# A change to a kernel

A Trainium2 kernel in raw Bass. Each change is traced through the code before it is run; then its result is given, and at the end why.

## The inputs

The reference program's inputs, by name, type and shape:

~~~text
x: float32 [16, 224, 512]
ctx_1024: float32 [16, 750, 512]
L0_attn_wq: float32 [512, 512]
L0_attn_aq: float32 [16, 512]
L0_attn_bq: float32 [512, 16]
L0_attn_wk: float32 [512, 512]
L0_attn_ak: float32 [16, 512]
L0_attn_bk: float32 [512, 16]
L0_attn_wv: float32 [512, 512]
L0_attn_av: float32 [16, 512]
L0_attn_bv: float32 [512, 16]
L0_attn_wo: float32 [512, 512]
L0_attn_ao: float32 [16, 512]
L0_attn_bo: float32 [512, 16]
L0_xattn_sa_wq: float32 [512, 512]
L0_xattn_sa_bq: float32 [512]
L0_xattn_sa_wk: float32 [512, 512]
L0_xattn_sa_bk: float32 [512]
L0_xattn_sa_wv: float32 [512, 512]
L0_xattn_sa_bv: float32 [512]
L0_xattn_ln1_g: float32 [512]
L0_xattn_ln1_b: float32 [512]
L0_xattn_ca_wq: float32 [512, 512]
L0_xattn_ca_bq: float32 [512]
L0_xattn_ca_wk: float32 [512, 512]
L0_xattn_ca_bk: float32 [512]
L0_xattn_ca_wv: float32 [512, 512]
L0_xattn_ca_bv: float32 [512]
L0_xattn_ln2_g: float32 [512]
L0_xattn_ln2_b: float32 [512]
L0_xattn_fc1_w: float32 [512, 2048]
L0_xattn_fc1_b: float32 [2048]
L0_xattn_fc2_w: float32 [2048, 512]
L0_xattn_fc2_b: float32 [512]
L0_xattn_ln3_g: float32 [512]
L0_xattn_ln3_b: float32 [512]
L0_ffn_w1: float32 [2048, 512]
L0_ffn_b1: float32 [2048]
L0_ffn_w2: float32 [512, 2048]
L0_ffn_b2: float32 [512]
~~~

## The kernel

This version passes the check below. Parts that the changes do not touch are left out, as marked.

~~~python
from contextlib import ExitStack
import math
import concourse.bass as bass
from concourse import mybir
ALU = mybir.AluOpType
ACT = mybir.ActivationFunctionType
AX = mybir.AxisListType
F32 = mybir.dt.float32
F16 = mybir.dt.float16
BF16 = mybir.dt.bfloat16
P = 128
D = 512
DC = D // P
T = 224
# ... lines 15 to 17 left out
TILES = (0, T - P)
# ... lines 19 to 36 left out
ORDERS = {
    "causal": (("S1 E1 M0 M1 row S2 qka qkb S3 spill V0 residual stack M2 V1 v0a M3 E0 V2 v0b S0 V3",
                 "E1 S1 row M0 S2 store qka M1 qkb v0a S3 V0 v0b V1 E0 M2 spill ot0 stack S0 V2 ot1 M3 V3",
                 "E1 S1 S2 x0 M0 V0 qka S3 V1 qkb M1 spill S0 E0 y0a y0b x1 M2 M3 V2 v0a v0b stack y1a y1b row V3",
                 "M0 norm load E1 S1 qka M1 S2 qkb V0 V1 M2 row E0 S3 M3 S0 v0a v0b V2 spill apply V3 stack"),
               (5, 3, 2, 1)),
    "self": (("M0 S1 residual S2 E1 qka M1 S3 qkb V0 spill V1 E0 M2 M3 row S0 V2 V3 v0a v0b stack",
                 "M0 norm row M1 S1 S2 S3 qka E1 qkb v0a V0 M2 spill M3 V1 E0 v0b V2 V3 stack apply S0",
                 "x0 S1 S2 M0 E1 qka qkb V0 S3 V1 M1 E0 v0a v0b spill x1 stack V2 V3 M2 M3 S0 row",
                 "S1 store load qka E1 M0 S2 M1 V0 qkb spill V1 M2 E0 S3 v0a v0b M3 S0 V2 row V3 stack"),
               (5, 3, 2, 1)),
    "cross": (("c4 E1 S2 k0a V0 V1 M0 k0b V2 M1 S3 q row M2 S4 V3 k1a M3 residual c5 S5 k1b M4 S6 V4 S7 S8 V5 v0a M5 "
                 "E0 S9 v0b V6 S10 spill V7 load M6 splitx S11 S0 V8 v1 S1 stack V9 M7 V10 V11",
                 "S2 k0a splitc0 E1 S3 k0b norm S4 V0 q k1a M0 k1b V1 M1 spill S5 apply x0 x1 stack V2 V3 V4 M2 "
# ... lines 51 to 54 left out
                 "M4 S9 V6 v0a M5 S10 S11 V7 V8 V9 spill M6 S0 v0b stack S1 V10 v1 store M7 V11"),
# ... lines 56 to 64 left out
class Batch:
# ... lines 66 to 70 left out
    def exists(self, total):
        return self.i is not None or 0 <= self.first < total
    def val(self, f):
        v = f(self.first)
        if self.i is None:
# ... lines 76 to 79 left out
    def number(self):
        return self.first if self.i is None else self.i * 2 + self.first
# ... lines 82 to 91 left out
class WeightSplit:
# ... lines 93 to 100 left out
    def sync(self, sp):
        for n, (src, _, _) in enumerate(self.pieces):
# ... lines 103 to 115 left out
    def scalar_start(self, act):
        for n, lora in enumerate(self.loras):
            for k in range(2):
                act.dma_start(self.ab[:, n, k, :], lora[k]).then_inc(self.ab_loaded, 16)
    def scalar(self, act):
        for n, (_, hi, _) in enumerate(self.pieces):
# ... lines 122 to 137 left out
class Preparation:
    def __init__(self, sem, small, pieces, memory, sums):
        self.pieces, self.sums_at = pieces, sums
        self.loaded, self.stored = [sem("loaded0"), sem("loaded1")], [sem("stored0"), sem("stored1")]
# ... lines 142 to 149 left out
        for k, (kind, *_) in enumerate(pieces):
# ... lines 151 to 153 left out
            counts[2 + k % 2] += {"split": 32, "round": 16}.get(kind, 0)
# ... lines 155 to 157 left out
    def worked(self, k):
# ... lines 159 to 162 left out
        return self.done, self.number(k, ("split", "round")) + 1
    def stored_through(self, sp, k):
        for place in range(2):
            last = max(j for j in range(k + 1) if j % 2 == place)
            sp.wait_ge(self.stored[place], self.stores[place][last // 2] + 32)
# ... lines 168 to 170 left out
        kind = self.pieces[m][0]
# ... lines 172 to 185 left out
    def store(self, pool, k):
        kind, place = self.pieces[k][0], k % 2
        pool.wait_ge(*self.worked(k))
        if kind == "split":
            for part, to in ((self.hi, self.pieces[k][2]), (self.lo, self.pieces[k][3])):
                pool.dma_start(to, part[:, place, :].rearrange("p (c n) -> p c n", c=2)).then_inc(self.stored[place], 16)
        else:
            pool.dma_start(self.pieces[k][3], self.hi[:, place, :].rearrange("p (c n) -> p c n", c=2)
                           ).then_inc(self.stored[place], 16)
    def all_stored(self, eng):
        for place in range(2):
            eng.wait_ge(self.stored[place], self.total_stored[place])
# ... lines 198 to 215 left out
    def gpsimd(self, pool, m):
# ... lines 217 to 223 left out
        wait(pool, self.stored[place], self.stores[place][k // 2])
        if self.pieces[k][0] == "split":
# ... lines 226 to 240 left out
        self.store(pool, k)
class Memory:
    def __init__(self, nc, st):
# ... lines 244 to 266 left out
        self.x_rows, self.x_res = sb("x_rows", [P, 2, 2, D]), sb("x_res", [P, 2, 2, D])
# ... lines 268 to 303 left out
class Jobs:
    def __init__(self):
        self.number, self.jobs = {}, []
        self.full_index, self.hi_index, self.free_index = {}, {}, {}
# ... lines 308 to 310 left out
    def add(self, layer, job, moved_out, split):
        self.take_bank(layer, job)
        self.full_index[job] = len(self.full_index)
        if moved_out:
            self.free_index[job] = len(self.free_index)
        if split:
# ... lines 317 to 324 left out
class Signals:
    def __init__(self, sem):
        self.x_rows_in = [sem("x_rows_in0"), sem("x_rows_in1")]
        self.x_res_in = [sem("x_res_in0"), sem("x_res_in1")]
        self.proj_full, self.proj_hi, self.proj_free = sem("proj_full"), sem("proj_hi"), sem("proj_free")
# ... lines 330 to 339 left out
        self.yn_done, self.stored = sem("yn_done"), sem("stored")
        self.w_in, self.z_done, self.res_done = sem("w_in"), sem("z_done"), sem("res_done")
        self.yg_done, self.y_done = sem("yg_done"), sem("y_done")
# ... lines 343 to 349 left out
class Attention:
    STACK_DMAS = 4
    def __init__(self, nc, signals, index, tag, mem, jobs, x_in, kv_in, x_out, w, biases, norm, before):
        self.index, self.tag, self.mem, self.jobs, self.before = index, tag, mem, jobs, before
        self.x_in, self.kv_in, self.x_out, self.w, self.biases, self.norm = x_in, kv_in, x_out, w, biases, norm
        self.NB = x_in.shape[0]
        self.b0, self.b_end = index * self.NB, (index + 1) * self.NB
        self.cross, self.causal = kv_in is not None, before is None
        self.has_wo = self.causal
# ... lines 359 to 370 left out
        self.tile0, self.pair0 = (0, 0) if before is None else (before.tile_end, before.pair_end)
        self.tile_end = self.tile0 + G * self.NB * self.QTILES
        self.pair_end = self.pair0 + G * self.NB * self.PAIRS
# ... lines 374 to 378 left out
        if biases is not None:
            self.b_cols, self.b_cols_done = sb(f"{tag}_b_cols", [P, 2, G]), s.b_cols_done
        self.x_rows_in, self.x_res_in, self.spilled, self.stacked, self.mrow_in = (
            s.x_rows_in, s.x_res_in, s.spilled, s.stacked, s.mrow_in)
        self.proj_full, self.proj_hi, self.proj_free = s.proj_full, s.proj_hi, s.proj_free
# ... lines 384 to 387 left out
        self.yn_done, self.stored = s.yn_done, s.stored
        self.w_in, self.z_done, self.res_done = s.w_in, s.z_done, s.res_done
        self.yg_done, self.y_done, self.v_bias_in, self.gain_in = s.yg_done, s.y_done, s.v_bias_in, s.gain_in
# ... lines 391 to 394 left out
        self.order = [line.split() for line in lines]
# ... lines 396 to 399 left out
        else:
            self.UNIT_JOBS, self.LAST_K, self.LAST_V = ["qk", "v0"], "qk", "v0"
            self.HALVED = ["qk", "v0", "y0", "y1"]
            self.IN_JOBS = ["x0", "x1"]
        self.OUT_JOBS = ["ot0", "ot1", "y0", "y1"] if self.has_wo else []
        self.UNSPLIT_JOBS = ["y0", "y1"] if self.cross else ["y0", "y1", "row"]
        self.ALL_JOBS = ([] if self.cross else self.IN_JOBS) + self.OUT_JOBS + self.UNIT_JOBS + ["row"]
        self.full_index, self.hi_index, self.free_index = jobs.full_index, jobs.hi_index, jobs.free_index
    def index_job(self, kind, b, g, n):
        if kind in self.ALL_JOBS and n != "first half":
            self.jobs.add(self, (kind, b, g), not self.by_scalar(kind), kind not in self.UNSPLIT_JOBS)
    def halves_of(self, kind, b, g):
        if kind in self.HALVED:
# ... lines 413 to 418 left out
        for kind in self.UNIT_JOBS:
# ... lines 420 to 433 left out
    def back(self, b, batches):
        return self if b - batches >= self.b0 else self.before
# ... lines 436 to 445 left out
    def released(self, kind, b, g):
        if self.by_scalar(kind):
            return self.proj_hi, self.hi_index[kind, b, g] + 1
        return self.proj_free, self.free_index[kind, b, g] + 1
# ... lines 450 to 460 left out
    def last_projected(self):
        return max(self.full_index[kind, self.b_end - 1, G - 1] + 1 for kind in self.UNIT_JOBS)
    def all_projected(self, b, g):
        return max(self.free_index[kind, b, g] + 1 for kind in self.UNIT_JOBS if kind[0] in "qk")
# ... lines 465 to 467 left out
        mem, KC, NCH, KT = self.mem, self.KC, self.NCH, self.KT
        if kind in ("x0", "x1"):
            k = int(kind[1])
            return mem.xt[:, b % 2, part, 2 * k:2 * k + 2, :], P, 2 * T, dict(c=2)
        if kind in ("ot0", "ot1"):
# ... lines 473 to 488 left out
    def source(self, kind, b, g, bank):
        _, parts, n, dims = self.destination(kind, b, g, 0)
        ps = self.mem.ps_proj[0:parts, bank, 0:n]
        if dims is None:
# ... lines 493 to 497 left out
        return S_X if kind[0] in "xo" else 1.0
    def parts_of(self, kind, b, g, bank):
        hi, lo, ps = self.destination(kind, b, g, 0)[0], self.destination(kind, b, g, 1)[0], self.source(kind, b, g, bank)
        if self.biases is None or kind[0] not in "qk":
            return [(hi, lo, ps, None)]
        if kind == "qk":
            return [(hi[:, i, :], lo[:, i, :], ps[:, i, :], self.b_cols[:, i, g:g + 1]) for i in range(2)]
        which = 0 if kind == "q" else 1
        return [(hi, lo, ps, self.b_cols[:, which, g:g + 1])]
    def o_view(self, g, c0, c1):
        return self.mem.o_raw[:, g % 2, :, :].rearrange("p t (h v) -> p t h v", h=GH)[:, :, :, c0:c1]
    def sync(self, sp, kind, b, g, n):
        mem, before = self.mem, self.before
        if kind == "load":
            if before is not None:
                sp.wait_ge(self.stored, 32 * (b - self.NB + 1))
            if b >= 2 and self.back(b, 2).cross:
                sp.wait_ge(self.x_split, b - 1 - self.b0)
            elif b >= 2:
                sp.wait_ge(self.proj_full, self.full_index["x1", b - 2, 0] + 1)
            for t, q0 in enumerate(TILES):
                rows, q0 = (T // 2, t * T // 2) if self.cross else (P, q0)
                sp.dma_start(mem.x_rows[0:rows, b % 2, t, :], self.x_in[b - self.b0, q0:q0 + rows, :]
                             ).then_inc(self.x_rows_in[b % 2], 16)
        elif kind == "load c":
            if b == self.b0:
                sp.wait_ge(self.rows_clear, 1)
            wait(sp, self.c_split, 3 * (b - self.b0 - 1) + n + 1 if b > self.b0 else 0)
            rows = self.kv_in[b - self.b0]
            if n < 2:
                two = rows[2 * n * P:(2 * n + 2) * P, :].rearrange("(c p) d -> p c d", p=P)
                sp.dma_start(mem.c_rows[:, 2 * n:2 * n + 2, :], two).then_inc(self.c_rows_in[n], 16)
            else:
                for c in (4, 5):
                    n_rows = min(P, self.KT - c * P)
                    sp.dma_start(mem.c_rows[0:n_rows, c, :], rows[c * P:c * P + n_rows, :]).then_inc(self.c_rows_in[n], 16)
        elif self.cross and kind in ("x0", "x1"):
            t = int(kind[1])
            if t == 0:
                sp.wait_ge(self.x_split, b - self.b0 + 1)
                sp.wait_ge(self.proj_full, self.back(b, 2).projected(b - 2))
            to = mem.xt[:, b % 2].rearrange("p i c t -> p (i c) t")
            sp.dma_start(to[:, :, t * T // 2:(t + 1) * T // 2], mem.x_parts[:, t].rearrange("p i d -> p (i d)"),
                         transpose=True).then_inc(self.xt_in[b % 2], 16)
        elif self.cross and kind in self.IN_JOBS:
            c = int(kind[1])
            if c == 0:
                sp.wait_ge(self.proj_full, before.full_index["x1", self.b0 - 2, 0] + 1 if b == self.b0 else
                           before.last_projected() if b == self.b0 + 1 else self.projected(b - 2))
            if c % 2 == 0:
                sp.wait_ge(self.c_split, 3 * (b - self.b0) + c // 2 + 1)
            n_rows = min(P, KT_PAD - c * P)
# ... lines 550 to 564 stand in the diff
            sp.dma_start(self.spill[g % 2], mem.proj[:, g % 2, 0:2 * T + 2 * self.KT]).then_inc(self.spilled[g % 2], 16)
        elif kind == "stack":
            sp.wait_ge(self.spilled[g % 2], 16 * ((G * b + g) // 2 + 1))
            width = T + self.KT
            heads, to = self.spill[g % 2].rearrange("(h d) n -> d h n", d=HD), self.stacks[self.place(b, g)]
            for r in range(2):
                sp.dma_start(to[(1 + r) * HD:(2 + r) * HD], heads[:, :, r * width:(r + 1) * width]
                             ).then_inc(self.stacked[g % 2], 16)
            sp.dma_start(to[0:HD, :, 0:T], heads[:, :, width:width + T]).then_inc(self.stacked[g % 2], 16)
            sp.dma_start(to[0:HD, :, T:], heads[:, :, T:width]).then_inc(self.stacked[g % 2], 16)
# ... lines 575 to 587 stand in the diff
        elif kind == "v bias in":
            if before.norm is not None:
                sp.wait_ge(self.res_done, before.NB)
            sp.dma_start(mem.v_bias[:, :], self.biases[:, 2 * D:3 * D].partition_broadcast(P)).then_inc(self.v_bias_in, 16)
        elif kind == "norm in":
            if before.norm is not None:
                sp.wait_ge(self.y_done, before.NB)
            sp.dma_start(mem.gain[:, :], self.norm[0].partition_broadcast(P)).then_inc(self.gain_in, 16)
            sp.dma_start(mem.shift[:, :], self.norm[1].partition_broadcast(P)).then_inc(self.gain_in, 16)
    def transposes(self, pe, bank, n, tiles):
        for rows, chunks, at in tiles:
            for c in range(chunks):
                k = rows.shape[0]
                last = pe.transpose(self.mem.ps_proj[:, bank, c * n + at:c * n + at + k],
                                    rows[:, c * P:(c + 1) * P], self.mem.ident[0:k, 0:k])
        return last
    def split_product(self, pe, out, left, right, halves=(0, 1)):
        for c in range(DC):
            if c // (DC // 2) in halves:
                for n, (i, j) in enumerate(((0, 0), (0, 1), (1, 0))):
                    mm = pe.matmul(out, left(i, c), right(j, c), start=c == 0 and n == 0,
                                   stop=c == DC - 1 and n == 2)
        return mm
    def project(self, pe, kind, b, g, bank, n, halves):
        mem, w, KC, KT = self.mem, self.w_part, self.KC, self.KT
        xt = mem.xt[:, b % 2]
        kvt = mem.ct[b % 2] if self.cross else xt
        if kind[0] == "v":
            c0, c1 = (0, min(4, self.NCH)) if kind == "v0" else (4, self.NCH)
            col = 2 * D + g * P
            wanted = range(c0, c1)
            if kind in self.HALVED:
                wanted = wanted[:len(wanted) // 2] if n == "first half" else wanted[len(wanted) // 2:]
            for c_ in wanted:
                out = mem.ps_proj[0:KC, bank, (c_ - c0) * P:(c_ - c0 + 1) * P]
                last = self.split_product(pe, out, lambda i, c: kvt[:, i, c, c_ * KC:(c_ + 1) * KC],
                                          lambda j, c: w[j][:, c, col:col + P])
            return last
        wanted = {"q": [(0, xt, 0, T, 0)], "k0": [(D, kvt, 0, KT // 2, 0)], "k1": [(D, kvt, KT // 2, KT // 2, 0)],
                  "qk": [(0, xt, 0, T, 0), (D, xt, 0, T, T)]}[kind]
        parts = halves
        if kind == "qk":
            wanted, parts = [wanted[i] for i in halves], (0, 1)
        for w0, rows, t0, nt, at in wanted:
            col = w0 + g * P
            out = mem.ps_proj[:, bank, at:at + nt]
            last = self.split_product(pe, out, lambda i, c: w[i][:, c, col:col + P],
                                      lambda j, c: rows[:, j, c, t0:t0 + nt], halves=parts)
        return last
    def tensor(self, pe, kind, b, g, n):
        mem, QTILES, HALF = self.mem, self.QTILES, self.HALF
        KC, KT, NCH = self.KC, self.KT, self.NCH
        if kind in self.ALL_JOBS:
            bank = self.jobs.bank(kind, b, g)
            halves = (0, 1) if kind not in self.HALVED else (0,) if n == "first half" else (1,)
            if 0 in halves:
                bank_released = self.jobs.bank_released(kind, b, g)
                if bank_released is not None:
                    pe.wait_ge(*bank_released)
            if kind in ("x0", "x1"):
# ... lines 648 to 650 left out
                last = self.transposes(pe, bank, T, [(mem.x_rows[:, b % 2, t, c0:c0 + 2 * P], 2, q0)
                                                     for t, q0 in enumerate(TILES)])
            elif kind in ("ot0", "ot1"):
                pe.wait_ge(self.o_done, self.no(b, G - 1, 1, 1))
                c0 = 2 * int(kind[2]) * P
                last = self.transposes(pe, bank, T, [(mem.o[:, b % 2, t, c0:c0 + 2 * P], 2, q0)
                                                     for t, q0 in enumerate(TILES)])
            elif kind == "row":
                pe.wait_ge(self.max_done, self.tile(b, g, QTILES))
                rows = self.MAX_ROWS
                for t, q0 in enumerate(self.MAX_TILES[0:2]):
                    last = pe.transpose(mem.ps_proj[0:GH, bank, q0:q0 + rows], self.mx[0:rows, self.place(b, g), t, :],
                                        mem.ident[0:rows, 0:rows])
            elif kind in ("y0", "y1"):
                if b == self.b0:
                    pe.wait_ge(self.first_weights.w_lo_done, 8)
                pe.wait_ge(self.proj_free, self.free_index["ot1", b, 0] + 1)
                q0 = TILES[int(kind[1])]
                last = self.split_product(pe, mem.ps_proj[:, bank, :], lambda i, c: mem.ot[:, i, c, q0:q0 + P],
# ... lines 670 to 681 left out
        elif kind == "max":
# ... lines 683 to 687 left out
            if self.cross:
                h, t = n // 2, n % 2
                for half in range(2):
                    last = pe.matmul(mem.ps_qk[:, half, 0:KT // 2], qs[0:96, h, TILES[t]:TILES[t] + P],
                                     ks[0:96, h, half * KT // 2:(half + 1) * KT // 2], start=True, stop=True)
            else:
# ... lines 694 to 698 left out
                for t, q0 in enumerate(self.MAX_TILES[0:2]):
                    last = pe.matmul(out[:, t, 0:keys[t]], qs[0:96, n, q0:q0 + rows], ks[0:96, n, 0:keys[t]],
                                     start=True, stop=not self.causal)
                    if self.causal:
                        last = pe.matmul(out[:, t, q0:q0 + rows], mem.mask_eye[:, 0:rows], mem.mask_q[:, 0:rows],
# ... lines 704 to 727 left out
        elif kind == "values":
# ... lines 729 to 731 left out
            if n == 0:
                pe.wait_ge(self.proj_free, self.free_index[self.LAST_V, b, g] + 1)
            pe.wait_ge(self.lo_done, self.pair(b, g, n + 1))
            h, c0 = n // (NCH // 2), 2 * (n % (NCH // 2))
            for c in (c0, c0 + 1):
                for t, q0 in enumerate(TILES):
                    at = (c - c0) * T + q0
# ... lines 739 to 743 left out
                    for k, (left, cols) in enumerate(both if c == 0 else both[::-1]):
# ... lines 745 to 749 left out
    def scalar(self, act, kind, b, g, n):
        mem, HALF = self.mem, self.HALF
        if n == "first half":
            return
        if kind in self.ALL_JOBS and self.by_scalar(kind):
# ... lines 755 to 758 left out
        elif kind in self.ALL_JOBS and kind not in self.UNSPLIT_JOBS:
# ... lines 760 to 762 left out
            for hi, _, ps, bias in self.parts_of(kind, b, g, self.jobs.bank(kind, b, g)):
                if bias is None:
# ... lines 765 to 783 left out
    def vector(self, dve, kind, b, g, n):
        mem, before = self.mem, self.before
        if n == "first half":
            return
        if kind in self.ALL_JOBS and not self.by_scalar(kind):
            bank = self.jobs.bank(kind, b, g)
            if kind[0] == "y":
                t = int(kind[1])
                dve.wait_ge(self.proj_full, self.full_index[kind, b, g] + 1)
                if t == 0:
                    wait(dve, self.yn_done, 2 * b)
                    dve.wait_ge(self.x_res_in[b % 2], 32 * (b // 2 + 1))
                dve.scalar_tensor_tensor(mem.z[:, t, :], mem.ps_proj[:, bank, :], 1.0 / S_STACK, mem.x_res[:, b % 2, t, :],
                                         ALU.mult, ALU.add).then_inc(self.proj_free, 1)
            elif kind == "row":
                dve.wait_ge(self.proj_full, self.full_index[kind, b, g] + 1)
                wait(dve, self.mrow_in[g % 2], 16 * ((G * b + g) // 2))
                dve.tensor_scalar(self.mrow[:, g % 2, :], mem.ps_proj[0:GH, bank, 0:T], -1.0 / S_QK, LIFT,
                                  ALU.mult, ALU.add).then_inc(self.proj_free, 1)
            else:
                dve.wait_ge(self.proj_hi, self.hi_index[kind, b, g] + 1)
                for hi, lo, ps, bias in self.parts_of(kind, b, g, bank):
                    if bias is None:
# ... lines 807 to 809 left out
                last.then_inc(self.proj_free, 1)
# ... lines 811 to 814 left out
                h, t = n // 2, n % 2
                dve.tensor_reduce(self.mx[:, at, t, h:h + 1], mem.ps_qk[:, :, 0:self.KT // 2], AX.XY, ALU.max
                                  ).then_inc(self.max_done, 1)
            else:
                rows = self.MAX_ROWS
                dve.tensor_reduce(self.mx[0:rows, at, :, n], mem.ps_qk[0:rows, n % 2, 0:2 * T].rearrange("p (t k) -> p t k", t=2),
                                  AX.X, ALU.max).then_inc(self.max_done, 1)
        elif kind == "scores":
            dve.wait_ge(self.exp_done, self.pair(b, g, n + 1))
            cols = slice(0, self.P_COLS)
            dve.tensor_tensor(mem.p_lo[0:self.KC, n % 4, cols], mem.ps_st[0:self.KC, self.st_bank(b, g, n), cols],
                              mem.p_hi[0:self.KC, n % 4, cols], ALU.subtract).then_inc(self.lo_done, 1)
        elif kind == "evacuate" and n == 1:
            dve.wait_ge(self.pv_evac, self.no(b, g, 2, 2))
            wait(dve, self.o_done, self.no(b, g, 1, -1))
            dve.reciprocal(mem.rden[:, g % 2, :, :].unsqueeze(3), self.o_view(g, HD, HD + 1)).then_inc(self.rden_done, 1)
        elif kind == "norm":
            if self.has_wo:
                dve.wait_ge(self.proj_free, self.free_index["y1", b, 0] + 1)
            else:
                dve.wait_ge(self.z_done, b - self.NB + 1)
            for t in range(2):
                dve.bn_stats(self.stats[:, t, :], mem.z[:, t, :]).then_inc(self.stats_done, 1)
            wait(dve, self.yn_done, 2 * b)
            dve.wait_ge(self.stats_done, 2 * b + 2)
            for t in range(2):
                dve.bn_aggr(self.mv[:, t, :], self.stats[:, t, :]).then_inc(self.mv_done, 1)
        elif kind == "set slot":
            if g >= 2:
                dve.wait_ge(self.pv_done, before.pair_end)
            elif g == 1 or n == 1:
                dve.wait_ge(self.proj_full, before.last_projected())
            if n == 0:
                dve.memset(self.ks(b, g)[96:97], S_QK).then_inc(self.slots_set, 1)
            else:
                dve.memset(self.vs(b, g)[:, :, :, HD:HD + 1], S_STACK).then_inc(self.slots_set, 1)
        elif kind == "clear rows":
            dve.memset(mem.c_rows[96:P, 5, :], 0.0).then_inc(self.rows_clear, 1)
        elif kind == "apply":
            dve.wait_ge(self.rstd_done, b + 1)
            if self.norm is None:
                wait(dve, self.stored, 32 * b)
            else:
                wait(dve, self.y_done, b - self.NB)
            for t in range(2):
                dve.tensor_scalar((mem.y if self.norm is None else mem.yn)[:, t, :], mem.z[:, t, :], self.mv[:, t, 0:1],
# ... lines 861 to 867 stand in the diff
            rows = mem.x_rows[0:T // 2, b % 2, :, :]
            pool.tensor_scalar(rows, rows, S_X, 1.0, ALU.mult, ALU.mult).then_inc(self.x_hi_done, 1)
            pool.wait_ge(self.x_hi_done, 2 * at + 1)
            pool.tensor_scalar(mem.x_parts[:, :, 0, :], rows, 1.0, 1.0, ALU.mult, ALU.mult).then_inc(self.x_hi_done, 1)
            pool.wait_ge(self.x_hi_done, 2 * at + 2)
            pool.tensor_tensor(mem.x_parts[:, :, 1, :], rows, mem.x_parts[:, :, 0, :], ALU.subtract
                               ).then_inc(self.x_split, 1)
        elif kind == "split c":
            chunks = slice(2 * n, 2 * n + 2)
            pool.wait_ge(self.c_rows_in[n], (16 if n < 2 else 32) * (at + 1))
            if at >= 1:
                pool.wait_ge(self.ct_in[(b - 1) % 2], 96 * ((at - 1) // 2 + 1))
            rows = mem.c_rows[:, chunks, :]
            pool.tensor_scalar(rows, rows, S_X, 1.0, ALU.mult, ALU.mult).then_inc(self.c_hi_done, 1)
            pool.wait_ge(self.c_hi_done, 6 * at + 2 * n + 1)
            pool.tensor_scalar(mem.c_parts[:, chunks, 0, :], rows, 1.0, 1.0, ALU.mult, ALU.mult).then_inc(self.c_hi_done, 1)
            pool.wait_ge(self.c_hi_done, 6 * at + 2 * n + 2)
            pool.tensor_tensor(mem.c_parts[:, chunks, 1, :], rows, mem.c_parts[:, chunks, 0, :], ALU.subtract
                               ).then_inc(self.c_split, 1)
        elif kind == "evacuate" and n == 1:
            u = G * b + g
            pool.wait_ge(self.pv_evac, self.no(b, g, 2, 2))
            wait(pool, self.o_done, u)
            pool.tensor_tensor(mem.o_sum[:, :, :, :], self.o_view(g, 0, HD), self.o_view(g, HD + 1, VW), ALU.add
                               ).then_inc(self.osum_done, 1)
            pool.wait_ge(self.osum_done, u + 1)
            pool.wait_ge(self.rden_done, u + 1)
            if g == 0 and b >= 2:
                if self.back(b, 2).has_wo:
                    pool.wait_ge(self.proj_full, self.full_index["ot1", b - 2, 0] + 1)
                else:
                    pool.wait_ge(self.z_done, b - 2 - self.NB + 1)
            out = mem.o[:, b % 2, :, g * P:(g + 1) * P].rearrange("p t (h d) -> p t h d", h=GH)
            pool.tensor_tensor(out, mem.o_sum[:, :, :, :],
                               mem.rden[:, g % 2, :, :].unsqueeze(3).to_broadcast([P, 2, GH, HD]),
                               ALU.mult).then_inc(self.o_done, 1)
            if g == 1 and self.biases is not None:
                if at == 0:
                    pool.wait_ge(self.v_bias_in, 16 * self.index)
                pool.wait_ge(self.x_res_in[b % 2], 32 * (b // 2 + 1))
                pool.tensor_tensor(mem.x_res[:, b % 2, :, :], mem.x_res[:, b % 2, :, :],
                                   mem.v_bias[:, :].unsqueeze(1).to_broadcast([P, 2, D]), ALU.add
                                   ).then_inc(self.res_done, 1)
            if g == G - 1 and not self.has_wo:
                pool.wait_ge(self.o_done, u + 1)
                pool.wait_ge(self.res_done, b - self.NB + 1)
                wait(pool, self.yn_done, 2 * b)
                pool.tensor_tensor(mem.z[:, :, :], mem.o[:, b % 2, :, :], mem.x_res[:, b % 2, :, :], ALU.add
                                   ).then_inc(self.z_done, 1)
        elif kind == "norm":
# ... lines 918 to 921 left out
        elif kind == "apply" and self.norm is not None:
            pool.wait_ge(self.yn_done, 2 * b + 2)
            if at == 0:
                pool.wait_ge(self.gain_in, 32 * self.index)
            wait(pool, self.stored, 32 * b)
            pool.tensor_tensor(mem.yn[:, :, :], mem.yn[:, :, :], mem.gain[:, :].unsqueeze(1).to_broadcast([P, 2, D]),
                               ALU.mult).then_inc(self.yg_done, 1)
            pool.wait_ge(self.yg_done, b - self.NB + 1)
            pool.tensor_tensor(mem.y[:, :, :], mem.yn[:, :, :], mem.shift[:, :].unsqueeze(1).to_broadcast([P, 2, D]),
                               ALU.add).then_inc(self.y_done, 1)
class FeedForward:
    ROWS = 2 * P
    FC, FB = FF // P, FF // 512
    def __init__(self, sem, mem, jobs, cross, x_in, x_skip, x_out, fc1, fc2, bit1, bit2, bit_biases, norm, b1_cols, b2_in,
                 w_mean):
        self.mem, self.jobs, self.cross = mem, jobs, cross
        self.x_in, self.x_skip, self.x_out = (a.rearrange("b t d -> (b t) d").rearrange("(n t) d -> n t d", t=self.ROWS)
                                              for a in (x_in, x_skip, x_out))
        self.NB = self.x_in.shape[0]
        self.last = self.NB - 1
        self.fc1, self.fc2, self.bit1, self.bit2, self.bit_biases, self.norm = fc1, fc2, bit1, bit2, bit_biases, norm
# ... lines 943 to 950 left out
        self.skip_in, self.skip_done, self.stored = sem("skip_in"), sem("skip_done"), sem("stored")
# ... lines 952 to 955 left out
        self.c_full, self.z_done, self.d_full, self.z2_done = sem("c_full"), sem("z_done"), sem("d_full"), sem("z2_done")
# ... lines 957 to 964 left out
    def views(self, mem):
# ... lines 966 to 979 left out
        self.skip_rows, self.z, self.y = mem.x_res[:, 0], mem.z, mem.y
# ... lines 981 to 1001 left out
    def x5(self, b):
        return self.mem.x_res[:, 1] if b < self.last else self.x_rows[:, 1 - b % 2]
    def step(self, b):
        def of(kind, at, tiles=(0, 1), n=0):
            return self, kind, at, tiles, n
        now, late, later, soon = 0 <= b < self.NB, 0 <= b - 1 < self.NB, 0 <= b - 2 < self.NB, b + 1 < self.NB
        if 0 < b and soon:
            yield of("load", b + 1)
        for n in range(self.FC // 2):
# ... lines 1011 to 1017 left out
            if late and n < len(chain) and chain[n] is not None:
# ... lines 1019 to 1061 left out
        yield from (of(kind, 0) for kind in ("norm5", "apply5", "x5", "x_scale", "x_round", "xq in"))
# ... lines 1063 to 1079 left out
        if kind in self.F_JOBS:
            if n == 0:
                self.jobs.take_bank(self, (kind, b, 0))
        elif kind in self.G_JOBS:
# ... lines 1084 to 1102 left out
    def sync(self, sp, kind, b, tiles, n):
        cross = self.cross
        if kind == "f1 in":
            sp.wait_ge(cross.c_split, 3 * cross.NB)
            for inputs in (cross.inputs_in(cross.b_end - 1, kind)[0] for kind in ("q", "k0")):
                sp.wait_ge(*inputs)
            sp.wait_ge(cross.proj_full, cross.projected(cross.b_end - 2))
# ... lines 1110 to 1112 left out
        elif kind == "f2 in":
            sp.wait_ge(cross.proj_full, cross.last_projected())
            sp.wait_ge(cross.pv_done, cross.pair(cross.b_end - 1, 2, 0))
# ... lines 1116 to 1124 left out
        elif kind == "vectors in":
            sp.wait_ge(cross.y_done, 2 * cross.NB)
            for dst, src in ((self.mem.gain, self.norm[0]), (self.mem.shift, self.norm[1]), (self.bb1, self.bit_biases[0]),
                             (self.bb2, self.bit_biases[1])):
                sp.dma_start(dst[:, :], src.partition_broadcast(P)).then_inc(self.vectors_in, 16)
        elif kind == "load":
            if b < 2:
                sp.wait_ge(cross.x_split, cross.NB)
            else:
                sp.wait_ge(self.z_done, 2 * (b - 1))
            sp.wait_ge(cross.stored, 32 * (cross.b0 + (self.ROWS * (b + 1) - 1) // T + 1))
            for t in range(2):
                sp.dma_start(self.x_rows[:, b % 2, t, :], self.x_in[b, t * P:(t + 1) * P, :]).then_inc(self.x_rows_in[b % 2], 16)
        elif kind == "skip":
            if b == 0:
                sp.wait_ge(cross.z_done, 2 * cross.NB - 1)
# ... lines 1141 to 1155 left out
        elif kind == "apply6":
            for t in tiles:
                sp.wait_ge(self.y_dve, self.done("y_dve", kind, b, t))
                sp.dma_start(self.x_out[b, t * P:(t + 1) * P, :], self.y[:, t, :]).then_inc(self.stored, 16)
    def tensor(self, pe, kind, b, tiles, n):
        mem, ROWS, FB, FC = self.mem, self.ROWS, self.FB, self.FC
        if kind in self.F_JOBS:
# ... lines 1163 to 1173 left out
            else:
# ... lines 1175 to 1181 left out
                for c in range(n % 2 * 2, n % 2 * 2 + 2):
                    for k, (w, x) in enumerate(((0, 0), (0, 1), (1, 0))):
# ... lines 1184 to 1187 left out
        elif kind in self.C0_PARTS or kind == "c1":
# ... lines 1189 to 1194 left out
            if t == 0 and chunks[0] == 0:
# ... lines 1196 to 1198 left out
                else:
                    pe.wait_ge(self.z_done, 2 * b)
            for c in chunks:
                for k, (x, w) in enumerate(((0, 0), (0, 1), (1, 0))):
# ... lines 1203 to 1206 left out
        elif kind in self.G_JOBS:
# ... lines 1208 to 1219 left out
        elif kind in ("d0", "d1"):
            t = tiles[0]
            if b == 0 and t == 0:
                pe.wait_ge(self.w2_in, 16 * len(self.w2_pieces))
                pe.wait_ge(self.cross.pv_evac, self.cross.no(self.cross.b_end, 0, 2, 0))
# ... lines 1225 to 1231 left out
        mem, ROWS, FB = self.mem, self.ROWS, self.FB
        if kind[0] == "f" and kind[1] != "x" and n < 3:
            return
        if kind in self.F_JOBS:
# ... lines 1236 to 1293 left out
    def vector(self, dve, kind, b, tiles, n):
        mem, FB, z = self.mem, self.FB, self.z
        if kind[0] == "f" and kind[1] != "x" and n < 3:
            return
        if kind in self.F_JOBS:
# ... lines 1299 to 1304 left out
        elif kind == "z":
# ... lines 1306 to 1309 left out
            if b == 0:
                dve.wait_ge(self.cross.yn_done, 2 * self.cross.b_end)
            elif t == 0:
                dve.wait_ge(self.x_dve, self.done("x_dve", "x_round", b - 1, 1))
            dve.scalar_tensor_tensor(z[:, t, :], mem.ps_c[:, t, :], UNSPLIT, self.x_rows[:, b % 2, t, :], ALU.mult, ALU.add
                                     ).then_inc(self.z_done, 1)
        elif kind == "norm3":
            dve.wait_ge(self.z_done, 2 * b + tiles[-1] + 1)
# ... lines 1318 to 1333 left out
        elif kind == "x_scale":
            dve.wait_ge(self.x_act, self.done("x_act", "x5", b, tiles[0]))
            self.scales(dve, 0, self.x_dve, self.begun("x_dve", kind, b, tiles[0], 0), self.x_pool,
                        self.done("x_pool", kind, b, tiles[0]), 1, tiles)
        elif kind == "x_round":
            at = slice(tiles[0], tiles[-1] + 1)
            for t in tiles:
                last = dve.tensor_scalar(z[:, t, :], self.x5(b)[:, t, :], self.to_int[:, 0, t:t + 1], MAGIC, ALU.mult, ALU.add)
            self.link(dve, last, self.x_dve, self.begun("x_dve", kind, b, tiles[0], 1))
            dve.tensor_scalar(self.xq[:, at, :], z[:, at, :], MAGIC, 127.0, ALU.subtract, ALU.min).then_inc(self.x_dve, 1)
        elif kind in self.G_JOBS:
            k, t = int(kind[1]), tiles[0]
            cols = slice(512 * (k % FB), 512 * (k % FB + 1))
            if b == 0 and k == 0:
                dve.wait_ge(self.vectors_in, 64)
            dve.wait_ge(self.g_full, self.g_index[kind, b, t] + 1)
            dve.scalar_tensor_tensor(self.hg[t][:, cols], mem.ps_g[:, self.g_bank(kind, b, t), :], self.to_real[:, 0, t:t + 1],
                                     self.bb1[:, cols], ALU.mult, ALU.add).then_inc(self.g_free, 1)
        elif kind[0:4] == "gelu":
            k, t = int(kind[4]), tiles[0]
            dve.wait_ge(self.gelu_done, 2 * FB * b + k + 1)
            dve.tensor_reduce(self.top[:, t, k % FB:k % FB + 1], self.hg[t][:, 512 * (k % FB):512 * (k % FB + 1)], AX.X,
                              ALU.max, apply_absolute_value=True).then_inc(self.h_dve, 1)
        elif kind == "h_scale":
            at, t = slice(tiles[0], tiles[-1] + 1), tiles[-1]
            first = self.begun("h_dve", kind, b, t, 0)
            dve.wait_ge(self.h_dve, self.done("h_dve", f"gelu{FB * t + FB - 1}", b, t))
            self.link(dve, dve.tensor_reduce(self.peak[:, 1, at], self.top[:, at, :], AX.X, ALU.max), self.h_dve, first + 1)
            dve.wait_ge(self.squares_done, 2 * FB * b + FB * t + FB)
            self.scales(dve, 1, self.h_dve, first + 1, self.h_pool, self.done("h_pool", kind, b, t), FB, tiles)
        elif kind == "h_round":
            for t in tiles:
                last = dve.tensor_scalar(self.hg[t], self.hg[t], self.to_int[:, 1, t:t + 1], MAGIC, ALU.mult, ALU.add)
            self.link(dve, last, self.h_dve, self.begun("h_dve", kind, b, tiles[0], 1))
            for t in tiles:
                last = dve.tensor_scalar(self.hq[t], self.hg[t], MAGIC, 127.0, ALU.subtract, ALU.min)
            last.then_inc(self.h_dve, 1)
        elif kind == "z2":
            t = tiles[0]
            dve.wait_ge(self.d_full, 2 * b + t + 1)
            if b > 0:
                dve.wait_ge(self.y_dve, self.done("y_dve", "apply6", b - 1, t))
            dve.scalar_tensor_tensor(self.z2[:, t, :], mem.ps_d[:, t, :], self.to_real[:, 1, t:t + 1], self.x5(b)[:, t, :],
                                     ALU.mult, ALU.add).then_inc(self.z2_done, 1)
        elif kind == "last":
            dve.wait_ge(self.y_pool, self.done("y_pool", "bias2", b, tiles[0]))
            self.row_stats(dve, self.z2, 2, self.y_dve, self.begun("y_dve", kind, b, tiles[0], 0), tiles)
        elif kind == "apply6":
            dve.wait_ge(self.y_pool, self.done("y_pool", "last", b, tiles[0]))
            wait(dve, self.stored, 32 * b)
            self.normalize(dve, self.y, self.z2, 2, tiles).then_inc(self.y_dve, 1)
    def root(self, pool, which, chain, first, tiles):
        at = slice(tiles[0], tiles[-1] + 1)
        self.link(pool, pool.tensor_scalar(self.ve[:, which, at], self.mv[:, which, at, 1], EPS, None, ALU.add), chain,
                  first + 1)
        pool.tensor_tensor(self.rstd[:, which, at], self.ve[:, which, at], self.mem.neghalf[:, 0:len(tiles)], ALU.pow
                           ).then_inc(chain, 1)
    def gpsimd(self, pool, kind, b, tiles, n):
        mem, at, t0 = self.mem, slice(tiles[0], tiles[-1] + 1) if tiles else None, tiles[0] if tiles else None
        def rows_of(vector):
            return vector[:, :].unsqueeze(1).to_broadcast([P, len(tiles), D])
        if kind == "skip add":
            pool.wait_ge(self.skip_in, 32 * (b + 1))
            if b == 0:
                pool.wait_ge(self.vectors_in, 64)
            pool.tensor_tensor(self.skip_rows, self.skip_rows, rows_of(mem.shift), ALU.add).then_inc(self.skip_done, 1)
        elif kind == "x bias":
            pool.wait_ge(self.x_rows_in[b % 2], 32 * (b // 2 + 1))
            pool.wait_ge(self.f_full, self.f_number("fx1", b) + 1)
            if b == 0:
                pool.wait_ge(self.b2_in, 16)
            pool.tensor_tensor(self.x_rows[:, b % 2], self.x_rows[:, b % 2], rows_of(mem.b2_row), ALU.add
                               ).then_inc(self.x_biased, 1)
        elif kind == "norm3":
            pool.wait_ge(self.x_dve, self.done("x_dve", kind, b, t0))
            self.root(pool, 0, self.x_pool, self.begun("x_pool", kind, b, t0, 0), tiles)
        elif kind == "apply3":
            pool.wait_ge(self.x_dve, self.done("x_dve", kind, b, t0))
            self.link(pool, pool.tensor_tensor(self.z[:, at, :], self.z[:, at, :], rows_of(mem.gain), ALU.mult), self.x_pool,
                      self.begun("x_pool", kind, b, t0, 1))
            pool.wait_ge(self.skip_done, b + 1)
            pool.tensor_tensor(self.z[:, at, :], self.z[:, at, :], self.skip_rows[:, at, :], ALU.add).then_inc(self.x_pool, 1)
        elif kind == "norm5":
            pool.wait_ge(self.x_dve, self.done("x_dve", kind, b, t0))
            self.root(pool, 1, self.x_pool, self.begun("x_pool", kind, b, t0, 0), tiles)
        elif kind == "x_scale":
            pool.wait_ge(self.x_dve, self.begun("x_dve", kind, b, t0, 2))
            pool.tensor_tensor(self.rms[:, 0, at], self.ms[:, 0, at], mem.neghalf[:, 0:len(tiles)], ALU.pow
                               ).then_inc(self.x_pool, 1)
        elif kind == "h_scale":
            pool.wait_ge(self.h_dve, self.begun("h_dve", kind, b, t0, 3))
            pool.tensor_tensor(self.rms[:, 1, at], self.ms[:, 1, at], mem.neghalf[:, 0:len(tiles)], ALU.pow
                               ).then_inc(self.h_pool, 1)
        elif kind == "bias2":
            pool.wait_ge(self.z2_done, 2 * b + tiles[-1] + 1)
            pool.tensor_tensor(self.z2[:, at, :], self.z2[:, at, :], rows_of(self.bb2), ALU.add).then_inc(self.y_pool, 1)
        elif kind == "last":
            pool.wait_ge(self.y_dve, self.done("y_dve", kind, b, t0))
            self.root(pool, 2, self.y_pool, self.begun("y_pool", kind, b, t0, 0), tiles)
def pipeline(nc, sems, x, ctx, x1, x2, x3, out, attn, loras, sa_parts, sa_bias, ln1, ca_parts, ca_bias, ln2, f1_parts, fc1_b,
# ... lines 1434 to 1437 left out
    with st:
        mem, jobs, signals = Memory(nc, st), Jobs(), Signals(sem)
        causal = Attention(nc, signals, 0, "causal", mem, jobs, x, None, x1, attn, None, None, None)
        own = Attention(nc, signals, 1, "self", mem, jobs, x1, None, x2, sa_parts, sa_bias, ln1, causal)
        cross = Attention(nc, signals, 2, "cross", mem, jobs, x2, ctx, x3, ca_parts, ca_bias, ln2, own)
        layers, NB = [causal, own, cross], x.shape[0]
        pieces = []
        for n, d in enumerate(attn):
# ... lines 1446 to 1456 left out
        def resolve(b, g=0):
            b, g = b + g // G, g % G
            return (layers[b // NB], b, g) if 0 <= b < NB * len(layers) else None
        def step(layer, b, g):
            turn = None
            if layer.index < 2 and g in PREP_GROUPS[layer.index]:
                turns = PREP_GROUPS[layer.index]
                turn = layer.index * NB * len(PREP_GROUPS[0]) + (b - layer.b0) * len(turns) + turns.index(g)
            table = causal if layer is own and b == own.b0 else layer
            if layer is own and b == own.b0 + 1 and g == 1:
                yield causal, "store", b - 2, 0, 0
            for token in table.order[g]:
# ... lines 1469 to 1494 left out
                elif token == "residual":
                    at, what = (layer, b, 0), (token, 0)
                else:
                    at, what = resolve(b - (2 if token == "store" and table is causal else 1)), (token, 0)
                if at is None or layer is own and at[0] is cross or layer is cross and b == cross.b0 and kind == "E" and at[0] is own:
                    continue
                if token in causal.OUT_JOBS and at[0] is not causal:
                    continue
                if token == "stack" and turn is not None and turn < len(prep) + 2:
# ... lines 1504 to 1530 left out
        def spread(work, among):
            for n, event in enumerate(among):
                yield from work[n * len(work) // len(among):(n + 1) * len(work) // len(among)]
                yield event
        def change():
            b0 = cross.b0
            loads = {(-3, 0): [("load", 0, 0), ("load c", 0, 0)], (-3, 1): [("load c", 0, 1), ("split x", 0, 0)],
                     (-3, 2): [("load c", 0, 2), ("split c", 0, 0)], (-3, 3): [("split c", 0, 1), ("load c", 1, 0)],
                     (-2, 0): [("split c", 0, 2), ("load c", 1, 1), ("load", 1, 0)], (-2, 1): [("load c", 1, 2)]}
# ... lines 1540 to 1556 left out
            yield cross, "split x", b0 + 1, 0, 0
            for n in range(3):
                yield cross, "split c", b0 + 1, 0, n
# ... lines 1560 to 1567 left out
        def turnover():
            def of(kind, b, *tiles):
                return ffn, kind, b, tiles, 0
            last = cross.b_end - 1
# ... lines 1572 to 1575 left out
            at = [n for n, event in enumerate(events) if event[1] == "c0 part 0"][0]
            first, rest = [of("fx0", 0, 0, 1), of("fx1", 0, 0, 1)] + events[:at], events[at:]
            steps = [list(step(cross, last, g)) for g in (1, 2, 3)]
            rows = [n for n, event in enumerate(steps[1]) if event[1] == "row"][0]
# ... lines 1580 to 1587 left out
            yield cross, "norm", last, 0, 0
            yield from parts[3:5]
            yield cross, "apply", last, 0, 0
            yield cross, "store", last, 0, 0
# ... lines 1592 to 1596 left out
        for b in range(NB):
            for g in range(G):
                events += step(causal, b, g)
                if (b, g) == (6, 0):
                    events += [(None, "second weights", 0, 0, 0), (own, "v bias in", own.b0, 0, 0),
                               (own, "norm in", own.b0, 0, 0)]
        for b in range(own.b0, own.b_end - 3):
# ... lines 1604 to 1609 left out
        last = cross.b_end - 1
        for b in range(cross.b0, cross.b_end):
            for g in range(G):
# ... lines 1613 to 1615 left out
                if (b, g) == (cross.b0, G - 1):
                    events.append((cross, "norm in", cross.b0, 0, 0))
        events += turnover()
        for b in range(1, ffn.NB):
            events += ffn.step(b)
        for layer, kind, b, g, n in events:
            if layer is not None:
# ... lines 1623 to 1625 left out
        def _(sp):
            for layer, kind, b, g, n in events:
                if layer is not None:
# ... lines 1629 to 1639 left out
                elif kind == "third weights":
                    preparation.stored_through(sp, 11)
                    sp.wait_ge(causal.proj_free, causal.free_index["y1", NB - 1, 0] + 1)
                    cross.sync(sp, "weights in", cross.b0, 0, 0)
            sp.wait_ge(signals.stored, 32 * NB * len(layers))
            sp.wait_ge(ffn.stored, 32 * ffn.NB)
        @block.tensor
        def _(pe):
            pe.wait_ge(const_pool, 1)
            pe.wait_ge(const_dve, 1)
            for layer, kind, b, g, n in events:
                if layer is not None:
# ... lines 1652 to 1655 left out
        def _(act):
            weights.scalar_start(act)
            act.wait_ge(const_dve, 1)
            for layer, kind, b, g, n in events:
                if layer is not None:
# ... lines 1661 to 1664 left out
        def _(dve):
            for slot in mem.stacks:
                dve.memset(slot[96:97, :, T:], S_QK)
            for n, slot in enumerate(mem.values):
                last = dve.memset(slot[:, :, :, HD:HD + 1], S_STACK)
            last.then_inc(const_dve, 1)
            for layer, kind, b, g, n in events:
                if layer is not None:
# ... lines 1673 to 1684 left out
        def _(pool):
# ... lines 1686 to 1701 left out
            for layer, kind, b, g, n in events:
                if (kind, b, n) == ("split c", cross.b0, 0):
                    preparation.all_stored(pool)
                if layer is not None:
# ... lines 1706 to 1710 left out
def decoder_layer(nc, x, ctx, attn, loras, sa, sa_bias, ln1, ca, ca_bias, ln2, fc1, fc1_b, fc2, fc2_b, ln3,
# ... lines 1712 to 1722 left out
    split, add, round_ = [], [], []
    for mats, parts in ((sa, sa_parts), (ca, ca_parts)):
        for n, m in enumerate(mats):
            for c in (0, 2):
                split.append(("split", in_rows(m)[:, c:c + 2, :],
                              *(p.rearrange("p (c n) -> p c n", c=DC)[:, c:c + 2, 512 * n:512 * (n + 1)] for p in parts),
                              S_WEIGHT))
    for n in range(FF // 512):
        for c in (0, 2):
            split.append(("split", in_rows(fc1)[:, c:c + 2, 512 * n:512 * (n + 1)], *(p[:, n, c:c + 2, :] for p in f1_parts),
                          S_W))
    for c in range(0, FF // P, 2):
        split.append(("split", in_rows(fc2)[:, c:c + 2, :],
                      *(p.rearrange("p (c n) -> p c n", n=D)[:, c:c + 2, :] for p in f2_parts), S_W))
    for which, (m, to) in enumerate(((in_rows(bit1), w1), (in_rows(bit2), w2))):
# ... lines 1738 to 1741 left out
    prep = split + add + [("mean", n) for n in range(5)] + round_
# ... lines 1743 to 1755 left out
        return nc.dram_tensor(name, a.shape, mybir.dt.from_np(a.dtype), kind="ExternalInput").ap()
# ... lines 1757 to 1777 left out
~~~

## The check

Each version is built for the chip and then run in the instruction-level simulator with its race detector on. The run must end, and the outputs must be finite and agree with the reference within bounds. A version can fail by a data race, a semaphore race, a deadlock, NaN or inf, wrong values, a read of memory that it has not written, or a refusal by the build. The simulator fills memory that was never written with NaN and refuses most reads of bytes that still belong to an earlier tile.

## Change 1, to the kernel above

~~~diff
--- before.py
+++ after.py
@@ -550,15 +550,6 @@
             to = mem.ct[b % 2].rearrange("p i c k -> p (i c) k")
             sp.dma_start(to[:, :, c * P:c * P + n_rows], mem.c_parts[0:n_rows, c].rearrange("p i d -> p (i d)"),
                          transpose=True).then_inc(self.ct_in[b % 2], 16)
-        elif kind == "residual":
-            if before is not None:
-                sp.wait_ge(self.stored, 32 * (b - self.NB + 1))
-            if b >= 2 and self.back(b, 2).has_wo:
-                sp.wait_ge(self.proj_free, self.free_index["y1", b - 2, 0] + 1)
-            elif b >= 2:
-                sp.wait_ge(self.z_done, b - 2 - self.NB + 1)
-            for t, q0 in enumerate(TILES):
-                sp.dma_start(mem.x_res[:, b % 2, t, :], self.x_in[b - self.b0, q0:q0 + P, :]).then_inc(self.x_res_in[b % 2], 16)
         elif kind == "spill":
             sp.wait_ge(self.proj_free, self.all_projected(b, g))
             wait(sp, self.stacked[g % 2], self.stack_count(b, g, 0))
@@ -575,13 +566,6 @@
         elif kind == "row":
             sp.wait_ge(*self.released(kind, b, g))
             sp.dma_start(self.qs(b, g)[96:97], self.mrow[:, g % 2, :]).then_inc(self.mrow_in[g % 2], 16)
-        elif kind == "store":
-            if self.norm is None:
-                sp.wait_ge(self.yn_done, 2 * b + 2)
-            else:
-                sp.wait_ge(self.y_done, b - self.NB + 1)
-            sp.dma_start(self.x_out[b - self.b0, 0:P, :], mem.y[:, 0, :]).then_inc(self.stored, 16)
-            sp.dma_start(self.x_out[b - self.b0, P:T, :], mem.y[2 * P - T:P, 1, :]).then_inc(self.stored, 16)
         elif kind == "weights in":
             for n in range(2):
                 sp.dma_start(self.w_part[n], self.w[n].rearrange("p (c n) -> p c n", c=DC)).then_inc(self.w_in, 16)
@@ -861,7 +845,23 @@
                                   self.rstd[:, t:t + 1], ALU.subtract, ALU.mult).then_inc(self.yn_done, 1)
     def gpsimd(self, pool, kind, b, g, n):
         mem, at = self.mem, b - self.b0
-        if kind == "split x":
+        if kind == "residual":
+            if self.before is not None:
+                pool.wait_ge(self.stored, 32 * (b - self.NB + 1))
+            if b >= 2 and self.back(b, 2).has_wo:
+                pool.wait_ge(self.proj_free, self.free_index["y1", b - 2, 0] + 1)
+            elif b >= 2:
+                pool.wait_ge(self.z_done, b - 2 - self.NB + 1)
+            for t, q0 in enumerate(TILES):
+                pool.dma_start(mem.x_res[:, b % 2, t, :], self.x_in[b - self.b0, q0:q0 + P, :]).then_inc(self.x_res_in[b % 2], 16)
+        elif kind == "store":
+            if self.norm is None:
+                pool.wait_ge(self.yn_done, 2 * b + 2)
+            else:
+                pool.wait_ge(self.y_done, b - self.NB + 1)
+            pool.dma_start(self.x_out[b - self.b0, 0:P, :], mem.y[:, 0, :]).then_inc(self.stored, 16)
+            pool.dma_start(self.x_out[b - self.b0, P:T, :], mem.y[2 * P - T:P, 1, :]).then_inc(self.stored, 16)
+        elif kind == "split x":
             pool.wait_ge(self.x_rows_in[b % 2], 32 * (b // 2 + 1))
             if at >= 1:
                 pool.wait_ge(self.xt_in[(b - 1) % 2], 32 * ((at - 1) // 2 + 1))
~~~

### Trace

1. The diff, hunk by hunk.
- Hunk 1 removes the "residual" branch from `Attention.sync`: waits on `stored`, `proj_free` or `z_done`, and two DMAs from `x_in` into `mem.x_res[:, b % 2, t, :]` that raise `x_res_in[b % 2]` by 16 each.
- Hunk 2 removes the "store" branch from `Attention.sync`: a wait on `yn_done` or `y_done`, and two DMAs from `mem.y` into `x_out` that raise `stored` by 16 each.
- Hunk 3 adds both branches, same waits, same operands, to `Attention.gpsimd`; "split x" becomes an `elif`.

2. Legality. The four DMAs are plain fp32 copies between DRAM and SBUF, without transpose or PSUM. The Trainium skill, "DMA: Bandwidth & Descriptors", ties only the plain transpose to SP and ACT and lets GpSimd issue direct copies; on that path all 16 engines post one increment each, so each DMA still adds 16. Slices: `mem.y[2 * P - T:P, 1, :]` is partitions 32 to 127, 96 rows, against `x_out[..., P:T, :]`, rows 128 to 223, also 96. Each of `stored` and `x_res_in` is now raised from the GpSimd queue only, since the `stored` of `FeedForward` and of `Preparation` are separate `sem(...)` calls. The lines that dispatch events to `gpsimd` are left out.

3. Counts. Totals are unchanged: `stored` gains 32 per batch, `x_res_in[b % 2]` gains 32 per second batch. The final `sp.wait_ge(signals.stored, 32 * NB * len(layers))` still matches. Is an intermediate value of `stored` ambiguous? Store b waits for `yn_done >= 2b + 2`; "apply" b on DVE first waits `stored >= 32 * b`. In normed layers the pool "apply" waits `stored >= 32 * b` before `y_done`. So store b is issued only after all earlier stores have landed, and every wait is a whole multiple of 32. For `x_res_in[0]`: residual 2 waits on `free_index["y1", 0, 0] + 1`, which follows DVE's wait for 32. The chain holds on either queue.

4. Can the pool now block on something that needs a later pool instruction? Each engine walks `events` in list order, so it is enough that the producers stand earlier in the list.
- Causal residual b stands in g = 0 of batch b; b = 0, 1 have no waits. For b = 2 it waits for y1 of batch 0. The tokens in `causal.OUT_JOBS` resolve to `b - 1`, so `y1a y1b` of batch 0 stand in g = 2 of batch 1, earlier. Their inputs, `o_done` from pool "evacuate" of batch 0, are earlier still.
- Causal store resolves to `b - 2` and stands in g = 1; the "apply" of that batch stands in g = 3 of the previous step.
- Self store in g = 3 resolves to `b - 1`; "apply" stands in g = 1 of the same step, on the pool itself, and `y_done` is raised before the store in the pool stream.
- Self residual at b = NB waits `stored >= 32`; the last, b = 2NB − 1, waits `32 * NB`, met by `yield causal, "store", b - 2` at `own.b0 + 1`, g = 1.
- Pool "evacuate" at g = 1 waits `x_res_in[b % 2]`; the residual stands in g = 0, and E tokens of unit 1 cannot precede it.
All these waits point backwards in the list, so no cycle arises from them.

5. Waits that leave the SP stream. Later SP DMAs inherited these: `stored >= 32(b − NB + 1)`, `proj_free` of y1(b − 2), `z_done`, `yn_done >= 2b + 2`, `y_done`. Remaining SP writes are tested for their own cover.
- "load" repeats `stored >= 32 * (b - self.NB + 1)` for the DRAM read of `x_in`, and waits `proj_full` of x1(b − 2) or `x_split` for `x_rows`. In the cross layer `x_rows` is read by "split x"; in the others by PE transposes. Both are covered in the branch.
- "spill" waits `proj_free` and `stacked`; "stack" waits `spilled`; "row" waits `released`. The overwrite of `stacks[place]` has no printed wait on the previous readers inside "stack"; the tail of "spill" lies between hunks and is left out. The lost waits concern batch b − 1 or earlier ones, while `all_projected(b, g)` in "spill" is a later PE-derived count, so the PE order inherited there is the stronger one.
- "v bias in": `before.norm` is None for the self layer, and `v_bias` has no earlier reader there; for cross it waits `res_done >= before.NB`.
- "norm in": for cross it waits `y_done >= before.NB`, covering both `gain` and `shift` readers.
- "third weights" waits y1 of the last causal batch by itself.

6. FeedForward on SP. "load" waits `cross.stored` for the rows it reads, and `x_split >= cross.NB` for `x_rows`. "vectors in" waits `cross.y_done >= 2 * cross.NB` for `gain` and `shift`. "skip" writes `skip_rows = mem.x_res[:, 0]` and waits `cross.z_done >= 2 * cross.NB - 1` at b = 0. The last reader of slot 0 for even NB is batch 3NB − 2, whose z count is (3NB − 2) − NB + 1 = 2NB − 1. The constant agrees. That read followed `res_done`, which followed `x_res_in`, so the residual write is ordered too. Is the DRAM read of `x_skip` ordered after its store? If it is x2, each row was stored before the cross loads that waited on `stored`, and SP itself passed those waits in "load". The views behind `bb1`, `bb2`, "f1 in" and "f2 in" are left out.

7. Write-after-read on `x_res` from the pool. For self and cross, the reader is the pool's own `tensor_tensor(mem.z, mem.o, mem.x_res)`; the branch keeps `pool.wait_ge(self.z_done, b - 2 - self.NB + 1)`, so it does not lean on queue order. At b = NB and NB + 1, `back(b, 2)` is causal and the wait is on DVE's `proj_free` for y1. The read of `mem.y` by the store is protected by `wait(dve, self.stored, 32 * b)` and `wait(pool, self.stored, 32 * b)`, both untouched.

8. Neighbours on the pool. The new instructions are DMAs behind semaphore waits; they touch no buffer that the adjacent "norm", "evacuate" or "split" instructions write without a semaphore. Preparation pieces interleave on the pool in list order, and their waits are partly left out. Each new DMA has 96 or 128 contiguous rows of 2 KiB, a small descriptor load. No remote writes exist, and the same skill page says a transpose next to ordinary DMAs needs nothing.

9. Weighing. Counts, shapes and event order are preserved, and the SP writes tested above have a cover. The remaining exposure is an unprinted SP branch that leaned on a lost wait, which would show as a data race. The riskiest new access is the pool's residual DMA over `x_res[:, b % 2]`, closed by `pool.wait_ge(self.z_done, b - 2 - self.NB + 1)`. The forecast is a pass.

Verdict before the run: it passes the check (chance of passing: 66 in 100).

### Result

The version failed with a data race.

~~~text
RaceCondition: Single-core race (core 0)
WRITE(at_y) without proper synchronization with prior op READ(at_y) that updates at_stored to 1520, but this WRITE only waited on at_stored >= 1504. The prior op is SDMA packets on SWDGE queue 0 (qPoolDynamic) engines 0,1,2,3,4,5,6,7,8,9,10,11,12,13,14,15 (#324 on engine 0).
Prior Instruction I-67023 :  PL DMACopy wait:S[at_y_done]>=32 out=[dt.float32@x3_set+1720320:[[512, 128], [1, 512]]] in=[dt.float32@at_y_set:[[1024, 128], [1, 512]]] queue=qPoolDynamic mode=Copy oob_is_err=True cce_op=AluOpType.bypass single_packet=False ant_dge_precooked=False  update:S[at_stored]+=16
Current Instruction I-62215 : DVE TensorScalarPtr wait:S[at_ffn_y_pool]>=3 out=[dt.float32@at_y_set:[[1024, 128], [1, 512]]] in=[dt.float32@at_stacks_set+4096:[[5376, 128], [1, 512]], dt.float32@at_masks_set+2860:[[3008, 128], [1, 1]], dt.float32@at_masks_set+2874:[[3008, 128], [1, 1]]] op0=AluOpType.subtract reverse0=False op1=AluOpType.mult reverse1=False apply_transpose=False is_tensor_scalar_addr=False is_scalar_tensor_tensor=False is_tensor_tensor_scan=False negate_second_output=False 
~~~

## Trying a fix

The prior op stores `x3` row 1720320 / 512 = 3360 = 15 * 224: batch 47 with NB = 16, matching `y_done >= 32`. Its first DMA raises `stored` from 1504 to 1520, its second to 1536. The current write is `apply6` of `FeedForward`, b = 0. There `wait(dve, self.stored, 32 * b)` concerns another semaphore and asks for nothing; 1504 = 32 * 47 comes through the pool's "apply". Formerly the store shared SP's rings with later feed-forward loads, whose writes follow its reads, so their completions likely ordered `mem.y`. Hunk 3's `pool.dma_start(self.x_out...` removes that. Step 7 overlooked this third writer. DVE needs `cross.stored >= 32 * cross.b_end` = 1536 before its first overwrite; waiting there delays no other writer. The attention writers of `mem.y` already wait on `stored`.

~~~diff
--- before.py
+++ after.py
@@ -1382,4 +1382,6 @@
             dve.wait_ge(self.y_pool, self.done("y_pool", "last", b, tiles[0]))
             wait(dve, self.stored, 32 * b)
+            if b == 0:
+                dve.wait_ge(self.cross.stored, 32 * self.cross.b_end)
             self.normalize(dve, self.y, self.z2, 2, tiles).then_inc(self.y_dve, 1)
     def root(self, pool, which, chain, first, tiles):
~~~

The wait reaches 1536, the total of `signals.stored`, so both reads of `mem.y` have ended before either tile is overwritten. The store precedes `apply6` in the event list and needs only `y_done`, so no cycle should arise. Later feed-forward batches inherit the order. The remaining risk is another access that leaned on SP's lost waits in an unprinted feed-forward branch; the three attention layers had already run without a report. Chance of passing: 85 in 100.

The patched version passed the check.

The run confirms that waiting for both store DMAs cures the fault; the patched version was not run on a chip. It gives up the overlap of the last store with `apply6` at b = 0 and with what DVE runs after it. "delays no other writer" is false: DVE runs in order, so its later writes wait too. That SP's rings ordered `mem.y` earlier rests on left-out lines, as the try's "likely" says.

## Why change 1 failed

The deciding rule, from the message: a write over a DMA's source must be ordered after that DMA's read. Before the change, queue order likely supplied this: within one ring a later packet's write comes after an earlier packet's read, so waiting on a later SP load also covers the store's packets on the rings that both used. Packets on another queue give no such order. On a chip only timing would keep the write from corrupting `x3` (not run).

The trace in hindsight. Step 7 went wrong: "The read of `mem.y` by the store is protected by `wait(dve, self.stored, 32 * b)` and `wait(pool, self.stored, 32 * b)`". It assumed that only `Attention` writes `mem.y`. Those waits cover stores up to b − 1, and the last store has no later attention "apply" behind it. The printed alias of `mem.y` in `FeedForward.views` shows the next writer, and step 2 had already noted that the `stored` semaphores are separate.

Step 6 followed the `x_res` alias on that same line but skipped `mem.y`. Step 5 listed only the waits that left SP, not the order among DMAs on its queue, so step 9 placed the remaining risk in unprinted branches.

Step 5 is also false that the tail of "spill" "is left out": its two waits and its DMA are all printed.

To carry over. When a DMA moves to another issuing queue, list every later writer of its source buffer, including a later stage that aliases it, and check that every trip, the last included, is covered by a wait on that DMA's own semaphore or by another order that survives the move. An attribute name that two classes share may name two semaphores, which then cover different DMAs.
